# A change to a kernel

A Trainium2 kernel in raw Bass. Each change is traced through the code before it is run; then its result is given, and at the end why.

## The inputs

From the reference program:

~~~python
kernel_name = 'mk_decoder_postln_d1_seqx_r4_1c386c'
~~~

The reference program's inputs, by name, type and shape:

~~~text
x: float32 [16, 256, 256]
ctx_1024: float32 [16, 256, 256]
L0_attn_Wq: float32 [256, 256]
L0_attn_bq: float32 [256]
L0_attn_Wk: float32 [256, 256]
L0_attn_bk: float32 [256]
L0_attn_Wv: float32 [256, 256]
L0_attn_bv: float32 [256]
L0_attn_Wo: float32 [256, 256]
L0_attn_bo: float32 [256]
L0_attn_pos_bias: float32 [16, 1023]
L0_xattn_igate_kernel: float32 [768, 4]
L0_xattn_igate_bias: float32 [4]
L0_xattn_fgate_kernel: float32 [768, 4]
L0_xattn_fgate_bias: float32 [4]
L0_xattn_outnorm_scale: float32 [256]
L0_ffn_w_gate: float32 [1024, 256]
L0_ffn_w_up: float32 [1024, 256]
L0_ffn_w_down: float32 [256, 1024]
~~~

## The kernel

This version passes the check below. Parts that the changes do not touch are left out, as marked.

~~~python
import concourse.bass as bass
import concourse.mybir as mybir
from contextlib import ExitStack
F32 = mybir.dt.float32
BF16 = mybir.dt.bfloat16
ALU = mybir.AluOpType
ACT = mybir.ActivationFunctionType
AX = mybir.AxisListType
B, S, D = 16, 256, 256
NH, DH = 16, 16
XH, XD = 4, 64
FI = 1024
P = 128
TT = S // P
KT = D // P
# ... lines 16 to 19 left out
RING = 8
# ... lines 21 to 27 left out
        self.sem, self.n = sem, per_batch
    def at(self, batch, k):
        return batch * self.n + k
def wait(eng, signal, batch, k):
    value = signal.at(batch, k)
    if isinstance(value, int) and value <= 0:
        return
    eng.wait_ge(signal.sem, value)
def build(nc, x, ctx, Wq, bq, Wk, bk, Wv, bv, Wo, bo, pos_bias, ig_w, ig_b, fg_w, fg_b, norm_w,
          w_gate, w_up, w_down, out):
    es = ExitStack()
    with es:
# ... lines 40 to 43 left out
        ident = sb("ident", [P, P])
# ... lines 45 to 51 left out
        bias = sb("bias", [P, TT, NH, S])
        wqT, wkT, wvT, woT = (sb(n, [P, KT, D]) for n in ("wqT", "wkT", "wvT", "woT"))
# ... lines 54 to 64 left out
        xT = sb("xT", [P, KT, S])
        qk_f = sb("qk_f", [P, 2, KT, S])
# ... lines 67 to 76 left out
        y1 = sb("y1", [P, TT, D])
# ... lines 78 to 82 left out
        x1T = sb("x1T", [P, KT, S])
        attT = x1T
        cx = sb("cx", [P, TT, D + XD])
        cxT = xT
# ... lines 87 to 91 left out
        md = sb("md", [XH, S], BF16)
        ms = sb("ms", [96, S], BF16)
        aT = sb("aT", [P, TT, XH])
        emT = sb("emT", [P, 2, TT, XH])
        dT = sb("dT", [P, 2, 3 * P])
        cT = sb("cT", [P, 2, 3 * P])
        cv = sb("cv", [P, TT, XH, XD + 1])
        nrm = sb("nrm", [P, 8, TT, XH])
        att = sb("att", [P, TT, D])
        hst = sb("hst", [P, TT, XH, 6])
        hmv = sb("hmv", [P, TT, XH, 2])
        y2 = sb("y2", [P, TT, D])
        x2 = sb("x2", [P, TT, D])
        fs = sb("fs", [P, 8, TT])
        xr = sb("xr", [P, TT, D])
        xq = sb("xq", [P, TT, D], BF16)
        xqT = sb("xqT", [P, KT, S], BF16)
# ... lines 109 to 113 left out
        y3 = y1
        ot = hq[:, :, :].rearrange("p t i -> p (t i)").bitcast(F32)[:, 0:TT * D].rearrange("p (t d) -> p t d", t=TT)
        wst = sc[:, :, :, :].rearrange("p r t k -> p (r t k)")
        rows = [th[0:1, 0, 0:D], th[0:1, 0, D:2 * D], th[0:1, 1, 0:D], th[0:1, 1, D:2 * D], y1[0:1, 0, :]]
# ... lines 118 to 132 left out
        pj_q, pj_k, pj_v = sig("pj_q"), sig("pj_k"), sig("pj_v")
        q_f, k_f = sig("q_f"), sig("k_f")
        v_sb = sig("v_sb")
# ... lines 136 to 142 left out
        ott, att_v, attT_ps, attT_sb = sig("ott", 2), sig("att_v", 4), sig("attT_ps"), sig("attT_sb")
        xb_g = sig("xb_g")
        wo_ps, ln1 = sig("wo_ps"), sig("ln1", 7)
        rs_g = [sig(f"rs_g{i}", 2) for i in range(3)]
        c_in = sig("c_in", 16 * TT)
        cxT_ps, cxT_sb, x1T_ps, x1T_sb = sig("cxT_ps"), sig("cxT_sb"), sig("x1T_ps"), sig("x1T_sb")
        gt_ps, gt_a, gt_v, ms_a = sig("gt_ps"), sig("gt_a", 4), sig("gt_v", 9), sig("ms_a")
        am_ps, am_a = sig("am_ps"), sig("am_a", 2)
        ar_ps, qk_ps, d_sb, c_sb, cv_ps, cv_sb = (sig("ar_ps", XH), sig("qk_ps", XH), sig("d_sb", 2 * XH),
                                                 sig("c_sb", XH), sig("cv_ps", XH), sig("cv_sb", XH))
        gn_v, gn_g, ln2, fq_v = sig("gn_v", 31), sig("gn_g", 4), sig("ln2", 6), sig("fq_v", 9)
        xq_ps, xq_sb = sig("xq_ps"), sig("xq_sb")
        g_ps, u_ps, th_a, h_v = sig("g_ps", 4), sig("u_ps", 4), sig("th_a", 4), sig("h_v", 8)
        hs_v, hr_a, hq_v = sig("hs_v", 12), sig("hr_a", 2), sig("hq_v", 2)
        hq_ps, hq_sb = sig("hq_ps", 2), sig("hq_sb", 2)
        y_ps, y_v, ln3 = sig("y_ps", 2), sig("y_v", 2), sig("ln3", 6)
        o_out = sig("o_out", 16)
        passed = {e.engine: sig(f"passed_{n}") for n, e in
# ... lines 161 to 174 stand in the diff
        def bank_of(name):
            return shared[names.index(name) % len(shared)]
        def live(batch):
            return not isinstance(batch, int) or 0 <= batch < B
        def lease(eng, name, b):
            n = names.index(name)
            for back in range(1, 2 * len(uses)):
                it, m = (b, n - back) if back <= n else (b - 1, n - back + len(uses))
                if m < 0:
                    break
                other, behind, freed, k = uses[m]
                if bank_of(other) is bank_of(name) and live(it - behind):
                    wait(eng, freed, it - behind, k)
                    break
            return bank_of(name)
# ... lines 190 to 192 left out
        def iterations(eng, body):
            for b in range(4):
                body(b)
            with eng.Fori(2, B // 2 - 1) as pair:
                body(pair * 2, 0)
                body(pair * 2 + 1, 1)
            for b in range(B - 2, B + 3):
# ... lines 200 to 209 left out
        def _(sp):
# ... lines 211 to 217 left out
            for part, (w, b_) in enumerate(((ig_w, ig_b), (fg_w, fg_b))):
                sp.dma_start(gate_w[:, :, 32 * part:32 * part + XH],
                             w.rearrange("(k p) h -> p k h", p=P)).then_inc(d_small.sem, 16)
                sp.dma_start(gate_b[32 * part:32 * part + XH, :],
                             b_.rearrange("(h a) -> h a", a=1)).then_inc(d_small.sem, 16)
            for half in range(2):
                for t in range(TT):
                    src = bass.AP(tensor=pos_bias.tensor, offset=half * 8 * 1023 + t * P + S - 1 - (S - 1),
                                  ap=[[1, P], [1023, 8], [1, S]])
                    sp.dma_start(bias[:, t, half * 8:half * 8 + 8, :], src).then_inc(d_bias.sem, 16)
# ... lines 228 to 233 left out
            def load_stack(n, par):
                for which, (st_, order) in enumerate(((qs, Q_PARTS), (ks, K_PARTS))):
                    wait(sp, split, n, 4 * which + 4)
                    if which == 0:
                        wait(sp, s_ps, n - 2, NH)
                    for g, part in enumerate(order):
                        dst = st_[par][16 * g:16 * g + 16, :, :].rearrange("r (h m) c -> r h (m c)", m=KT)
                        src = parts[:, part, which, :, :].rearrange("p m c -> p (m c)")
                        sp.dma_start(dst, src).then_inc(stack.sem, 16)
            def body(b, par=None):
                par = b % 2 if par is None else par
# ... lines 245 to 248 left out
                if live(c):
                    wait(sp, cv_ps, c - 1, XH)
                    for t in range(TT):
                        sp.dma_start(cx[:, t, 0:D], ctx[c][t * P:t * P + P, :])\
                            .then_inc(c_in.sem, 16)
                if live(b + 1):
                    load_stack(b + 1, 1 - par)
                if live(b + 2):
                    wait(sp, xb_g, b, 1)
                    wait(sp, pj_xT, b, 1)
                    sp.dma_start(xin[:, par, :, :], x[b + 2].rearrange("(t p) d -> p t d", p=P))\
# ... lines 260 to 262 left out
            wait(sp, o_out, B, 0)
        @block.gpsimd
        def _(pool):
            def step(ins, n):
                ins.then_inc(g_set.sem, 1)
            step(pool.memset(ident[:], 0.0), 1)
# ... lines 269 to 273 left out
            for t in (ident, ident_b):
# ... lines 275 to 286 left out
            step(pool.memset(cx[:], 1.0), 18)
# ... lines 288 to 295 left out
            step(pool.memset(magic[:], MAGIC), n + 1)
            def rstd(which, batch, ready, k):
                wait(pool, ready, batch, k)
                apart(pool)
                pool.tensor_scalar(ve[:, which, :], mv[:, which, :, 1], 1e-5, None, ALU.add)\
                    .then_inc(rs_g[which].sem, 1)
# ... lines 302 to 308 stand in the diff
                    wait(pool, stack, n - 1, 16 * 12)
                    wait(pool, y_ps, n - 4, TT)
                apart(pool)
# ... lines 312 to 317 stand in the diff
                wait(pool, split, n, 4 * which + 3)
                pool.tensor_tensor(parts[:, 2, which, :, :], src, parts[:, 1, which, :, :], ALU.subtract)\
                    .then_inc(split.sem, 1)
            def negated(b, s):
                lin = b * NH + s
                pool.wait_ge(s_mx.sem, TT * (lin + 1))
# ... lines 324 to 326 left out
            def body(b, par=None):
                par = b % 2 if par is None else par
                n, c, f = b + 1, b - 1, b - 2
                for s in range(NH):
# ... lines 331 to 335 left out
                    if live(f) and s == 1:
# ... lines 337 to 340 left out
                        pool.tensor_tensor(nrm[:, 7, :, :], nrm[:, 6, :, :],
                                           minus_half[:, 0:TT * XH].rearrange("p (t h) -> p t h", t=TT), ALU.pow)\
                            .then_inc(gn_g.sem, 1)
                    if live(f) and s == 2:
                        wait(pool, gn_v, f, 31)
                        pool.tensor_tensor(y2[:], y2[:], nw_bc[:, :].unsqueeze(1).to_broadcast([P, TT, D]), ALU.mult)\
                            .then_inc(gn_g.sem, 1)
                        wait(pool, gn_g, f, 3)
# ... lines 349 to 360 stand in the diff
                            pool.wait_ge(v_set.sem, V_BC)
                        wait(pool, x_in, b, 16)
                        pool.tensor_tensor(xb[:], xin[:, par, :, :],
                                           bo_bc[:, :].unsqueeze(1).to_broadcast([P, TT, D]), ALU.add)\
# ... lines 365 to 372 stand in the diff
        @block.tensor
        def _(pe):
            pe.wait_ge(g_set.sem, G_ALL)
            pe.wait_ge(d_w.sem, 16 * 4)
            for k in range(8):
                i, t = k // KT, k % KT
                for o in range(KT):
                    ins = pe.transpose(pb[k][:, o * P:o * P + P],
                                       wst2[:, i * 512 + o * D + t * P:i * 512 + o * D + t * P + P], ident[:])
                ins.then_inc(p_set.sem, 1)
            pe.wait_ge(v_set.sem, V_ROWS)
            for i in range(2):
                ins = pe.matmul(pb[0][:, i * D:i * D + D], ones[0:1, :], rows[2 + i], start=True, stop=True)
            ins.then_inc(p_set.sem, 1)
            pe.matmul(pb[1][:, 0:D], ones[0:1, :], rows[4], start=True, stop=True).then_inc(p_set.sem, 1)
# ... lines 388 to 395 left out
            for k in range(6):
# ... lines 397 to 400 left out
                for j in range(FT):
                    src = tern[w][:, half * FI + j * P:half * FI + j * P + P] if w == 2 else \
                        tern[w][:, j * D + half * P:j * D + half * P + P]
                    ins = pe.transpose(bank[:, j * P:j * P + P], src, ident_b[:])
                ins.then_inc(p_set.sem, 1)
            def transposes(bank, src, idn, ins_sig):
                for kt in range(KT):
                    for t in range(TT):
                        ins = pe.transpose(bank[:, kt * S + t * P:kt * S + t * P + P],
                                           src[:, t, kt * P:kt * P + P], idn)
                ins.then_inc(ins_sig.sem, 1)
            def scores(b, s, par):
# ... lines 413 to 417 left out
                for t in range(TT):
                    ins = pe.matmul(pS[s % 2][:, t * S:t * S + S], qs[par][:, s, t * P:t * P + P],
                                    ks[par][:, s, :], start=True, stop=True)
                ins.then_inc(s_ps.sem, 1)
            def turned(b, s):
# ... lines 423 to 428 left out
                for kt in range(TT):
                    for t in range(TT):
                        ins = pe.transpose(bank[:, kt * S + t * P:kt * S + t * P + P],
                                           sc[:, s % RING, t, kt * P:kt * P + P], ident[:])
                ins.then_inc(t_ps.sem, 1)
            def values(b, g, par):
                G = b * NG + g
                wait(pe, p_sb, b, GH * g + GH)
                if g == 0:
                    wait(pe, v_sb, b, 1)
                if not (isinstance(G, int) and G < 1):
                    pe.wait_ge(o_sb.sem, G)
                for kt in range(TT):
                    for j in range(GH):
                        hd = g * GH + j
                        ins = pe.matmul(pO[32 * j:32 * j + 32, 0:S], va[par][:, kt, hd, :],
                                        pr[:, hd % RING, kt, :], start=(kt == 0), stop=(kt == TT - 1))
                ins.then_inc(o_ps.sem, 1)
            def proj_xT(n, par, bank):
                wait(pe, x_in, n, 16)
                transposes(bank, xin[:, par, :, :], ident[:], pj_xT)
            def proj_t(n, w, bank, done):
                wait(pe, xT_sb, n, 1)
                for m in range(KT):
                    for kt in range(KT):
                        ins = pe.matmul(bank[:, m * S:m * S + S], w[:, kt, m * P:m * P + P], xT[:, kt, :],
                                        start=(kt == 0), stop=(kt == KT - 1))
                ins.then_inc(done.sem, 1)
            def rows_by(lhs, w, bank, done):
                for t in range(TT):
                    for kt in range(KT):
                        ins = pe.matmul(bank[:, t * D:t * D + D], lhs[:, kt, t * P:t * P + P], w[:, kt, :],
                                        start=(kt == 0), stop=(kt == KT - 1))
                ins.then_inc(done.sem, 1)
            def gate_up(f, b, i):
                t, j = i // 2, i % 2
                for w, nm, done in ((wg, "g", g_ps), (wu, "u", u_ps)):
                    bank = lease(pe, f"{nm}{i}", b)
                    if i == 0:
                        wait(pe, xq_sb, f, 1)
                    for kt in range(KT):
                        ins = pe.matmul(bank[:, :], xqT[:, kt, t * P:t * P + P], w[:, kt, j * 512:j * 512 + 512],
                                        start=(kt == 0), stop=(kt == KT - 1))
                    ins.then_inc(done.sem, 1)
            def mem_scores(c, b, hh):
                bank = lease(pe, f"ar{hh}", b)
                if hh == 0:
                    wait(pe, ms_a, c, 1)
                    wait(pe, gt_v, c, 9)
                sel = xhead_sel[0:68, hh, :]
                pe.matmul(bank[:, 0:S], sel, ms[0:68, :], start=True, stop=False, skip_group_check=True)
                pe.matmul(bank[:, S:S + P], sel, ms[0:68, P:S], start=False, stop=False, skip_group_check=True)
                pe.matmul(bank[:, 0:P], ident_b[:], causal[:], start=False, stop=False, skip_group_check=True)
                pe.matmul(bank[:, S:S + P], ident_b[:], causal[:], start=False, stop=True,
                          skip_group_check=True).then_inc(ar_ps.sem, 1)
                bank = lease(pe, f"qk{hh}", b)
                r = slice(64 * (hh % 2), 64 * (hh % 2) + 64)
                pe.matmul(bank[:, 0:S], cxT[r, hh // 2, 0:P], x1T[r, hh // 2, :], start=True, stop=True)
                pe.matmul(bank[:, S:S + P], cxT[r, hh // 2, P:S], x1T[r, hh // 2, P:S], start=True, stop=True)\
                    .then_inc(qk_ps.sem, 1)
            def mem_values(c, b, hh):
                bank = lease(pe, f"cv{hh}", b)
                wait(pe, c_sb, c, hh + 1)
                m = cT[:, hh % 2, :]
                def vo(t):
                    v = cx[:, t, hh * XD:hh * XD + XD]
                    return bass.AP(tensor=v.tensor, offset=v.offset, ap=[list(v.ap[0]), [D - hh * XD, 2], [1, XD]])
                pe.matmul(bank[:, 0:P], m[:, 0:P], vo(0), start=True, stop=True)
                pe.matmul(bank[:, P:S], m[:, P:S], vo(0), start=True, stop=False)
                pe.matmul(bank[:, P:S], m[:, S:S + P], vo(1), start=False, stop=True)\
                    .then_inc(cv_ps.sem, 1)
            def inner_turned(f, b, t):
                bank = lease(pe, f"hq{t}", b)[:, :].bitcast(BF16)
                wait(pe, hq_v, f, t + 1)
                for j in range(FT):
                    ins = pe.transpose(bank[:, j * P:j * P + P], hq[:, t, j * P:j * P + P], ident_b[:])
                ins.then_inc(hq_ps.sem, 1)
            def down(f, b, t):
                bank = lease(pe, f"y{t}", b)
                wait(pe, hq_sb, f, t + 1)
                for j in range(FT):
                    ins = pe.matmul(bank[:, 0:D], hqT[:, t, j, :], wd[:, j, :], start=(j == 0), stop=(j == FT - 1))
                ins.then_inc(y_ps.sem, 1)
            def body(b, par=None):
# ... lines 513 to 518 stand in the diff
                    elif live(n):
                        scores(n, s + LEAD - NH, 1 - par)
                    if live(b):
                        turned(b, s)
                    if s == 1:
                        if live(c):
                            values(c, NG - 1, 1 - par)
                    elif s % GH == 1 and live(b):
                        values(b, s // GH - 1, par)
                    if s == 0:
                        if live(n):
                            proj_xT(n, 1 - par, lease(pe, "xT", b))
                        if live(f):
                            mem_values(f, b, 3)
                    if live(n) and s == 1:
# ... lines 534 to 541 stand in the diff
                            bank = lease(pe, f"ott{t}", b)
# ... lines 543 to 571 stand in the diff
                            pe.matmul(bank[0:64, 0:S], gate_w[:, 2 + kt, :], cxT[:, kt, :], start=(kt == 0), stop=False)
                        wait(pe, x1T_sb, c, 1)
                        for kt in range(KT):
# ... lines 575 to 581 stand in the diff
                        wait(pe, gt_v, c, 5)
                        apart(pe)
# ... lines 584 to 608 stand in the diff
            proj_t(0, wkT, bank_of("k"), pj_k)
            wait(pe, q_f, 0, 1)
            wait(pe, k_f, 0, 1)
            rows_by(xT, wvT, bank_of("v"), pj_v)
            wait(pe, v_sb, 0, 1)
            for s in range(LEAD):
# ... lines 615 to 617 left out
        def _(act):
            def flat(a):
                return a.rearrange("p a b -> p (a b)")
            def negated(b, s):
                act.wait_ge(s_mx.sem, TT * (b * NH + s) + 1)
                act.activation(sc[:, s % RING, 0, :], sc[:, s % RING, 0, :], ACT.Identity,
                               bias=mx[:, s % RING, 0:1], scale=-1.0).then_inc(neg_a.sem, 1)
            def body(b, par=None):
# ... lines 626 to 631 stand in the diff
                            G = b * NG + s // GH - 1
                            if not (isinstance(G, int) and G < 1):
                                act.wait_ge(o_ps.sem, G)
                        act.activation(flat(pr[:, s % RING, :, :]), pT[s % 2][:, :], ACT.Exp, scale=-1.0)\
                            .then_inc(p_sb.sem, 1)
                    if s % GH == 2:
                        bb, g = (c, NG - 1) if s == 2 else (b, s // GH - 1)
                        if live(bb):
# ... lines 640 to 642 left out
                            act.activation(oT[:, g, :], pO[:, 0:S], ACT.Copy).then_inc(o_sb.sem, 1)
# ... lines 644 to 648 left out
                    if live(n):
                        if s == 0:
                            xT_copy(n)
                        if s == 1:
                            q_copy(n)
                        if s == 2:
# ... lines 655 to 680 stand in the diff
                        act.activation(gt[:, :], bank_of("gates")[0:64, 0:S], ACT.Identity, bias=gate_b[:, :])\
                            .then_inc(gt_a.sem, 1)
                        wait(act, gt_a, c, 1)
                        act.activation(sp[r, :], gt[r, :], ACT.Abs).then_inc(gt_a.sem, 1)
                        wait(act, gt_a, c, 2)
# ... lines 686 to 692 stand in the diff
                    if live(c) and s == 11:
                        wait(act, gt_v, c, 8)
                        wait(act, ar_ps, c - 1, XH)
                        act.activation(ms[32:32 + XH, :], md[:, :], ACT.Copy).then_inc(ms_a.sem, 1)
                        wait(act, am_ps, c, 1)
                        wait(act, d_sb, c - 1, 2 * XH)
                        view = bank_of("am")[:, 0:2 * P].rearrange("p (t r) -> p t r", t=TT)
                        act.activation(aT[:, :, :], view[:, :, 0:XH], ACT.Copy).then_inc(am_a.sem, 1)
                        wait(act, gn_v, c - 2, 18)
                        act.activation(emT[:, 1 - par, :, :], view[:, :, 32:32 + XH], ACT.Exp, scale=-1.0)\
                            .then_inc(am_a.sem, 1)
# ... lines 704 to 722 stand in the diff
                wait(act, cv_ps, c, hh + 1)
                if hh == 0:
                    wait(act, gn_v, c - 1, 31)
                act.activation(cv[:, :, hh, :], bank_of(f"cv{hh}")[:, 0:S].rearrange("p (t d) -> p t d", t=TT)
                               [:, :, 0:XD + 1], ACT.Copy).then_inc(cv_sb.sem, 1)
            def xT_copy(n):
                wait(act, pj_xT, n, 1)
                wait(act, pj_v, n - 1, 1)
                wait(act, qk_ps, n - 3, XH)
                act.activation(flat(xT[:, :, :]), bank_of("xT")[:, :], ACT.Copy).then_inc(xT_sb.sem, 1)
            def q_copy(n):
                wait(act, pj_q, n, 1)
                wait(act, split, n - 1, 4)
                for m in range(KT):
                    ins = act.activation(qk_f[:, 0, m, :], bank_of("q")[:, m * S:m * S + S], ACT.Identity,
                                         bias=bqk[:, 0, m:m + 1], scale=DH ** -0.5)
                ins.then_inc(q_f.sem, 1)
            def k_copy(n):
                wait(act, pj_k, n, 1)
                wait(act, split, n - 1, 8)
                for m in range(KT):
                    ins = act.activation(qk_f[:, 1, m, :], bank_of("k")[:, m * S:m * S + S], ACT.Identity,
                                         bias=bqk[:, 1, m:m + 1], scale=1.0)
                ins.then_inc(k_f.sem, 1)
            def gate_tanh(f, i):
                wait(act, g_ps, f, i + 1)
                if i == 0:
                    wait(act, fq_v, f, 9)
                wait(act, h_v, f, 2 * i - 3) if i >= 2 else wait(act, h_v, f - 1, 2 * i + 5)
                act.activation(th[:, i % 2, :], bank_of(f"g{i}")[:, :], ACT.Tanh, scale=fs[:, 5, i // 2:i // 2 + 1])\
                    .then_inc(th_a.sem, 1)
            def scaled(f, t):
                wait(act, hs_v, f, 6 * t + 6)
                act.activation(h[:, t, :], h[:, t, :], ACT.Identity, bias=magic[:, :], scale=hs[:, 4, t:t + 1])\
                    .then_inc(hr_a.sem, 1)
            def inner_copy(f, t):
                wait(act, hq_ps, f, t + 1)
                wait(act, y_ps, f - 1, t + 1)
                wait(act, stack, min(f + 3, B - 1) if isinstance(f, int) else f + 3, 16 * 12)
                act.activation(flat(hqT[:, t, :, :]), bank_of(f"hq{t}")[:, :].bitcast(BF16), ACT.Copy)\
                    .then_inc(hq_sb.sem, 1)
# ... lines 764 to 772 left out
        def _(dve):
# ... lines 774 to 783 left out
            for k in range(8):
                w, kt = (wqT, wkT, wvT, woT)[k // KT], k % KT
                dve.wait_ge(p_set.sem, k + 1)
                if k < 4:
                    step(dve.tensor_copy(w[:, kt, :].rearrange("p (m r h) -> p h m r", m=KT, r=DH),
                                         pb[k][:, 0:D].rearrange("p (h m r) -> p h m r", m=KT, r=DH)))
# ... lines 790 to 836 left out
            def stats(y, which, signal, batch, k0):
                for t in range(TT):
                    dve.bn_stats(st[:, which, t, :], y[:, t, :]).then_inc(signal.sem, 1)
                wait(dve, signal, batch, k0 + 2)
                apart(dve)
                for t in range(TT):
                    dve.bn_aggr(mv[:, which, t, :], st[:, which, t, :]).then_inc(signal.sem, 1)
            def normed(o, y, which, signal, batch):
                wait(dve, rs_g[which], batch, 2)
                for t in range(TT):
                    dve.tensor_scalar(o[:, t, :], y[:, t, :], mv[:, which, t, 0:1], rs[:, which, t:t + 1],
                                      ALU.subtract, ALU.mult).then_inc(signal.sem, 1)
            def v_copy(n, par):
                wait(dve, pj_v, n, 1)
                wait(dve, o_ps, n - 2, NG)
                dve.tensor_tensor(va[par][:, :, :, 0:DH], bank_of("v")[:, :].rearrange("p (t h r) -> p t h r", t=TT, h=NH),
                                  bv_bc[:, :].rearrange("p (h r) -> p h r", h=NH).unsqueeze(1)
                                  .to_broadcast([P, TT, NH, DH]), ALU.add).then_inc(v_sb.sem, 1)
            def head_stats(c, hh):
                wait(dve, cv_sb, c, hh + 1)
                for t in range(TT):
                    dve.bn_stats(hst[:, t, hh, :], cv[:, t, hh, 0:XD]).then_inc(gn_v.sem, 1)
            def head_scale(f, par):
# ... lines 860 to 862 left out
                for t in range(TT):
                    for hh in range(XH):
                        dve.bn_aggr(hmv[:, t, hh, :], hst[:, t, hh, :]).then_inc(gn_v.sem, 1)
                total = cv[:, :, :, XD]
                wait(dve, am_a, f, 2)
                dve.scalar_tensor_tensor(nrm[:, 0, :, :], total, -1.0, total, ALU.mult, ALU.max).then_inc(gn_v.sem, 1)
                v(17)
                dve.tensor_tensor(nrm[:, 1, :, :], nrm[:, 0, :, :], emT[:, par, :, :], ALU.max).then_inc(gn_v.sem, 1)
# ... lines 871 to 879 left out
            def head_norm(f):
# ... lines 881 to 883 left out
                wait(dve, ln2, f - 1, 6)
                apart(dve)
                for t in range(TT):
                    for hh in range(XH):
                        dve.tensor_scalar(y2[:, t, hh * XD:hh * XD + XD], cv[:, t, hh, 0:XD], hmv[:, t, hh, 0:1],
                                          nrm[:, 4, t, hh:hh + 1], ALU.subtract, ALU.mult).then_inc(gn_v.sem, 1)
            def quantised(f):
                v = lambda k: wait(dve, fq_v, f, k)
                wait(dve, ln2, f, 6)
                dve.tensor_reduce(fs[:, 0, :], x2[:], AX.X, ALU.max, apply_absolute_value=True).then_inc(fq_v.sem, 1)
                v(1)
                dve.tensor_scalar(fs[:, 1, :], fs[:, 0, :], 1e-5, None, ALU.max).then_inc(fq_v.sem, 1)
                v(2)
                dve.reciprocal(fs[:, 2, :], fs[:, 1, :]).then_inc(fq_v.sem, 1)
                v(3)
                dve.tensor_scalar(fs[:, 3, :], fs[:, 2, :], 127.0, None, ALU.mult).then_inc(fq_v.sem, 1)
                v(4)
                for t in range(TT):
                    dve.tensor_scalar(xr[:, t, :], x2[:, t, :], fs[:, 3, t:t + 1], MAGIC, ALU.mult, ALU.add)\
                        .then_inc(fq_v.sem, 1)
                v(6)
                wait(dve, xq_ps, f - 1, 1)
                dve.tensor_scalar(xq[:], xr[:], MAGIC, 127.0, ALU.subtract, ALU.min).then_inc(fq_v.sem, 1)
                wait(dve, th_a, f - 1, 4)
                dve.tensor_scalar(fs[:, 5, :], fs[:, 1, :], w_gu[:, 0:1], None, ALU.mult).then_inc(fq_v.sem, 1)
                dve.scalar_tensor_tensor(fs[:, 4, :], fs[:, 1, :], w_gu[:, 1:2], fs[:, 1, :], ALU.mult, ALU.mult)\
                    .then_inc(fq_v.sem, 1)
            def gated(f, i):
# ... lines 912 to 915 left out
                dve.scalar_tensor_tensor(dst, th[:, i % 2, :], 1.0, gb[:, :], ALU.add, ALU.mult).then_inc(h_v.sem, 1)
                wait(dve, h_v, f, 2 * i + 1)
                wait(dve, u_ps, f, i + 1)
                dve.tensor_tensor(dst, dst, ub[:, :], ALU.mult).then_inc(h_v.sem, 1)
            def inner_scale(f, t):
                v = lambda k: wait(dve, hs_v, f, 6 * t + k)
                c_ = lambda k: hs[:, k, t:t + 1]
                wait(dve, h_v, f, 4 * t + 4)
# ... lines 924 to 940 left out
            def ffn_residual(f, t):
                bank = bank_of(f"y{t}")
                wait(dve, y_ps, f, t + 1)
                wait(dve, hs_v, f, 6 * t + 6)
                dve.scalar_tensor_tensor(y3[:, t, :], bank[:, 0:D], hs[:, 5, t:t + 1], x2[:, t, :], ALU.mult, ALU.add)\
                    .then_inc(y_v.sem, 1)
            def mem_weights(c, hh):
                wait(dve, qk_ps, c, hh + 1)
                wait(dve, d_sb, c, 2 * hh + 2)
                wait(dve, cv_ps, c, hh - 1) if hh >= 2 else wait(dve, cv_ps, c - 1, hh + 3)
                dve.scalar_tensor_tensor(cT[:, hh % 2, :], bank_of(f"qk{hh}")[:, 0:3 * P], XD ** -0.5, dT[:, hh % 2, :],
                                         ALU.mult, ALU.mult).then_inc(c_sb.sem, 1)
            def gates(c):
                r, z = slice(32, 32 + XH), slice(0, XH)
                v = lambda k: wait(dve, gt_v, c, k)
                wait(dve, gt_a, c, 4)
                dve.scalar_tensor_tensor(sp[r, :], gt[r, :], 0.0, sp[r, :], ALU.min, ALU.subtract).then_inc(gt_v.sem, 1)
                v(1)
                dve.tensor_tensor_scan(cs[:, :], sp[r, :], zeros[r, :].to_broadcast([XH, S]), 0.0, ALU.add, ALU.add)\
# ... lines 960 to 967 left out
                wait(dve, ar_ps, c - 1, XH)
# ... lines 969 to 975 left out
                dve.tensor_tensor(ms[64:64 + XH, :], mm[:, 1, :], md[:, :], ALU.subtract).then_inc(gt_v.sem, 1)
            def body(b, par=None):
                par = b % 2 if par is None else par
                n, c, f, e = b + 1, b - 1, b - 2, b - 3
                for s in range(NH):
# ... lines 981 to 985 left out
                    if s == 0:
                        if live(f):
                            head_stats(f, 2)
                        if live(e):
                            wait(dve, o_out, e - 1, 16)
                            normed(ot, y3, 2, ln3, e)
                    if live(f) and s == 1:
                        head_stats(f, 3)
# ... lines 994 to 1001 stand in the diff
                            wait(dve, ott, c, t + 1)
                            dve.reciprocal(rec[:, t, :], bank[:, :, DH]).then_inc(att_v.sem, 1)
                            wait(dve, att_v, c, 2 * t + 1)
                            wait(dve, attT_ps, c - 1, 1)
                            dve.tensor_tensor(att[:, t, :].rearrange("p (h r) -> p h r", h=NH), bank[:, :, 0:DH],
                                              rec[:, t, :].unsqueeze(2).to_broadcast([P, NH, DH]), ALU.mult)\
                                .then_inc(att_v.sem, 1)
# ... lines 1009 to 1025 stand in the diff
                        if s == 8:
                            inner_scale(f, 0)
                    if live(c) and s == 9:
                        gates(c)
                    if live(f) and s == 10:
                        inner_quantised(f, 0)
# ... lines 1032 to 1034 left out
                    if live(c) and 12 <= s < 12 + XH:
# ... lines 1036 to 1040 left out
                    if live(f) and s == 15:
                        ffn_residual(f, 1)
                        wait(dve, y_v, f, 2)
                        stats(y3, 2, ln3, f, 0)
            dve.wait_ge(g_set.sem, G_ALL)
            v_copy(0, 0)
# ... lines 1047 to 1054 left out
def kernel(**inputs):
# ... lines 1056 to 1065 left out
    args.append(nc.dram_tensor("out", (B, S, D), _mybir.dt.float32, kind="ExternalOutput").ap())
# ... lines 1067 to 1069 left out
~~~

## The check

Each version is built for the chip and then run in the instruction-level simulator with its race detector on. The run must end, and the outputs must be finite and agree with the reference within bounds. A version can fail by a data race, a semaphore race, a deadlock, NaN or inf, wrong values, a read of memory that it has not written, or a refusal by the build. The simulator fills memory that was never written with NaN and refuses most reads of bytes that still belong to an earlier tile. The race detector takes semaphore waits and drains, with what follows from them, as order. Queue order serves between TensorE's matmuls and transposes, except in the row-tile case below; on another engine it does not order a compute instruction's write after an earlier compute instruction's read, whatever the distance. It also counts as data races, when nothing orders them, two engines on one PSUM bank and 32-partition quadrant, reads included; two matmuls from different row tiles of one tiling mode into one bank and quadrant; and two Pool instructions in which different Q7 cores both read or both write the same 16 partitions, the cores being counted from each operand's start partition. A wait on an engine's compute instruction covers its earlier compute instructions. Most reads of SBUF or PSUM bytes last written under another tensor's name are refused, padding included.

## Change 1, to the kernel above

~~~diff
--- before.py
+++ after.py
@@ -161,14 +161,14 @@
                   (("pe", nc.tensor), ("dve", nc.vector), ("pool", nc.gpsimd))}
         uses = [
             ("xT", -1, xT_sb, 1), ("cv3", 2, cv_sb, 4), ("q", -1, q_f, 1), ("k", -1, k_f, 1),
-            ("v", -1, v_sb, 1), ("ott0", 1, att_v, 2), ("ott1", 1, att_v, 4), ("attT", 1, attT_sb, 1),
-            ("wo", 1, ln1, 1), ("xqT", 2, xq_sb, 1), ("cxT", 1, cxT_sb, 1),
-            ("g0", 2, h_v, 1), ("u0", 2, h_v, 2), ("g1", 2, h_v, 3), ("u1", 2, h_v, 4), ("x1T", 1, x1T_sb, 1),
-            ("gates", 1, gt_a, 1), ("g2", 2, h_v, 5), ("u2", 2, h_v, 6), ("g3", 2, h_v, 7), ("u3", 2, h_v, 8),
+            ("ott0", 1, att_v, 2), ("ott1", 1, att_v, 4), ("v", -1, v_sb, 1), ("attT", 1, attT_sb, 1),
+            ("wo", 1, ln1, 1), ("cxT", 1, cxT_sb, 1), ("xqT", 2, xq_sb, 1), ("x1T", 1, x1T_sb, 1),
+            ("g0", 2, h_v, 1), ("u0", 2, h_v, 2), ("gates", 1, gt_a, 1), ("g1", 2, h_v, 3), ("u1", 2, h_v, 4),
+            ("g2", 2, h_v, 5), ("u2", 2, h_v, 6), ("g3", 2, h_v, 7), ("u3", 2, h_v, 8),
             ("am", 1, am_a, 2), ("hq0", 2, hq_sb, 1),
             ("ar0", 1, d_sb, 2), ("qk0", 1, c_sb, 1), ("y0", 2, y_v, 1),
-            ("ar1", 1, d_sb, 4), ("qk1", 1, c_sb, 2), ("cv0", 1, cv_sb, 1), ("hq1", 2, hq_sb, 2),
-            ("ar2", 1, d_sb, 6), ("qk2", 1, c_sb, 3), ("cv1", 1, cv_sb, 2), ("y1", 2, y_v, 2),
+            ("ar1", 1, d_sb, 4), ("qk1", 1, c_sb, 2), ("hq1", 2, hq_sb, 2), ("cv0", 1, cv_sb, 1),
+            ("ar2", 1, d_sb, 6), ("qk2", 1, c_sb, 3), ("y1", 2, y_v, 2), ("cv1", 1, cv_sb, 2),
             ("ar3", 1, d_sb, 8), ("qk3", 1, c_sb, 4), ("cv2", 1, cv_sb, 3),
         ]
         names = [u[0] for u in uses]
@@ -302,7 +302,7 @@
                 wait(pool, rs_g[which], batch, 1)
                 pool.tensor_tensor(rs[:, which, :], ve[:, which, :], minus_half[:, 0:TT], ALU.pow)\
                     .then_inc(rs_g[which].sem, 1)
-            def splits(n, which):
+            def split_high(n, which):
                 src = qk_f[:, which, :, :]
                 wait(pool, (q_f, k_f)[which], n, 1)
                 if which == 0:
@@ -312,6 +312,8 @@
                 pool.tensor_scalar(parts[:, 0, which, :, :], src, 1.0, 0.0, ALU.mult, ALU.add).then_inc(split.sem, 1)
                 wait(pool, split, n, 4 * which + 1)
                 pool.tensor_tensor(src, src, parts[:, 0, which, :, :], ALU.subtract).then_inc(split.sem, 1)
+            def split_low(n, which):
+                src = qk_f[:, which, :, :]
                 wait(pool, split, n, 4 * which + 2)
                 apart(pool)
                 pool.tensor_scalar(parts[:, 1, which, :, :], src, 1.0, 0.0, ALU.mult, ALU.add).then_inc(split.sem, 1)
@@ -349,12 +351,10 @@
                         pool.tensor_tensor(y2[:], y2[:], x1[:, par, :, :], ALU.add).then_inc(gn_g.sem, 1)
                     if live(f) and s == 4:
                         rstd(1, f, ln2, 4)
-                    if live(n) and s == 3:
-                        splits(n, 0)
-                    if live(n) and s == 4:
-                        splits(n, 1)
-                    if live(c) and s == 6:
+                    if live(c) and s == 5:
                         rstd(0, c, ln1, 5)
+                    if live(n) and 3 <= s < 7:
+                        (split_high, split_low)[(s - 3) % 2](n, (s - 3) // 2)
                     if live(b) and s == 8:
                         wait(pool, ln1, c, 1)
                         if isinstance(b, int) and b == 0:
@@ -365,8 +365,9 @@
                             .then_inc(xb_g.sem, 1)
                     if live(f) and s == 15:
                         rstd(2, f, ln3, 4)
-            splits(0, 0)
-            splits(0, 1)
+            for which in range(2):
+                split_high(0, which)
+                split_low(0, which)
             for s in range(NEG_LEAD):
                 negated(0, s)
             iterations(pool, body)
@@ -513,6 +514,8 @@
                 par = b % 2 if par is None else par
                 n, c, f = b + 1, b - 1, b - 2
                 for s in range(NH):
+                    if live(c) and 12 <= s < 12 + XH:
+                        mem_scores(c, b, s - 12)
                     if s + LEAD < NH:
                         if live(b):
                             scores(b, s + LEAD, par)
@@ -534,8 +537,6 @@
                         proj_t(n, wqT, lease(pe, "q", b), pj_q)
                     if live(n) and s == 2:
                         proj_t(n, wkT, lease(pe, "k", b), pj_k)
-                    if live(n) and s == 3:
-                        rows_by(xT, wvT, lease(pe, "v", b), pj_v)
                     if live(c) and s == 3:
                         wait(pe, o_sb, c, NG)
                         for t in range(TT):
@@ -543,29 +544,31 @@
                             for g in range(NG):
                                 ins = pe.transpose(bank[:, g * P:g * P + P], oT[:, g, t * P:t * P + P], ident[:])
                             ins.then_inc(ott.sem, 1)
-                    if live(c) and s == 5:
+                    if live(n) and s == 4:
+                        rows_by(xT, wvT, lease(pe, "v", b), pj_v)
+                    if live(c) and s == 4:
                         bank = lease(pe, "attT", b)
                         wait(pe, att_v, c, 4)
                         transposes(bank, att[:, :, :], ident[:], attT_ps)
-                    if live(c) and s == 6:
+                    if live(c) and s == 5:
                         bank = lease(pe, "wo", b)
                         wait(pe, attT_sb, c, 1)
                         rows_by(attT, woT, bank, wo_ps)
-                    if live(f) and s == 6:
+                    if live(c) and s == 6:
+                        bank = lease(pe, "cxT", b)
+                        wait(pe, c_in, c, 16 * TT)
+                        transposes(bank, cx[:, :, 0:D], ident[:], cxT_ps)
+                    if live(f) and s == 7:
                         bank = lease(pe, "xqT", b)[:, :].bitcast(BF16)
                         wait(pe, fq_v, f, 9)
                         transposes(bank, xq[:, :, :], ident_b[:], xq_ps)
                     if live(c) and s == 7:
-                        bank = lease(pe, "cxT", b)
-                        wait(pe, c_in, c, 16 * TT)
-                        transposes(bank, cx[:, :, 0:D], ident[:], cxT_ps)
-                    if live(f) and s in (7, 8):
-                        gate_up(f, b, s - 7)
-                    if live(c) and s == 8:
                         bank = lease(pe, "x1T", b)
                         wait(pe, ln1, c, 7)
                         transposes(bank, x1[:, 1 - par, :, :], ident[:], x1T_ps)
-                    if live(c) and s == 9:
+                    if live(f) and s == 7:
+                        gate_up(f, b, 0)
+                    if live(c) and s == 8:
                         bank = lease(pe, "gates", b)
                         wait(pe, cxT_sb, c, 1)
                         for kt in range(KT):
@@ -575,7 +578,7 @@
                             ins = pe.matmul(bank[0:64, 0:S], gate_w[:, kt, :], x1T[:, kt, :], start=False,
                                             stop=(kt == KT - 1))
                         ins.then_inc(gt_ps.sem, 1)
-                    if live(f) and s in (9, 10):
+                    if live(f) and s in (8, 9, 10):
                         gate_up(f, b, s - 7)
                     if live(c) and s == 11:
                         bank = lease(pe, "am", b)
@@ -584,25 +587,12 @@
                         for t in range(TT):
                             ins = pe.transpose(bank[:, t * P:t * P + 64], am[:, t * P:t * P + P], ident[0:64, 0:64])
                         ins.then_inc(am_ps.sem, 1)
-                    if live(f) and s == 11:
-                        inner_turned(f, b, 0)
-                    if live(c) and s == 12:
-                        mem_scores(c, b, 0)
-                    if live(f) and s == 12:
-                        down(f, b, 0)
-                    if live(c) and s == 13:
-                        mem_scores(c, b, 1)
-                        mem_values(c, b, 0)
-                    if live(f) and s == 13:
-                        inner_turned(f, b, 1)
-                    if live(c) and s == 14:
-                        mem_scores(c, b, 2)
-                        mem_values(c, b, 1)
-                    if live(f) and s == 14:
-                        down(f, b, 1)
-                    if live(c) and s == 15:
-                        mem_scores(c, b, 3)
-                        mem_values(c, b, 2)
+                    if live(f) and s in (11, 13):
+                        inner_turned(f, b, (s - 11) // 2)
+                    if live(f) and s in (12, 14):
+                        down(f, b, (s - 12) // 2)
+                    if live(c) and s >= 13:
+                        mem_values(c, b, s - 13)
             pe.wait_ge(v_set.sem, V_ALL)
             proj_xT(0, 0, bank_of("xT"))
             proj_t(0, wqT, bank_of("q"), pj_q)
@@ -626,6 +616,17 @@
                 par = b % 2 if par is None else par
                 n, c, f = b + 1, b - 1, b - 2
                 for s in range(NH):
+                    if live(c) and 12 <= s < 12 + XH:
+                        hh = s - 12
+                        bank = bank_of(f"ar{hh}")
+                        wait(act, ar_ps, c, hh + 1)
+                        if hh == 0:
+                            wait(act, am_a, c, 2)
+                        wait(act, c_sb, c, hh - 1) if hh >= 2 else wait(act, c_sb, c - 1, hh + 3)
+                        act.activation(dT[:, hh % 2, 0:S], bank[:, 0:S], ACT.Exp, bias=aT[:, 0, hh:hh + 1])\
+                            .then_inc(d_sb.sem, 1)
+                        act.activation(dT[:, hh % 2, S:S + P], bank[:, S:S + P], ACT.Exp, bias=aT[:, 1, hh:hh + 1])\
+                            .then_inc(d_sb.sem, 1)
                     if live(b):
                         wait(act, t_ps, b, s + 1)
                         if s % GH == 0:
@@ -655,26 +656,26 @@
                             k_copy(n)
                     if live(f) and s == 0:
                         mem_out(f, 3)
-                    if live(c) and s == 5:
+                    if live(c) and s == 4:
                         wait(act, attT_ps, c, 1)
                         wait(act, qk_ps, c - 1, XH)
                         act.activation(flat(attT[:, :, :]), bank_of("attT")[:, :], ACT.Copy).then_inc(attT_sb.sem, 1)
-                    if live(f) and s == 6:
+                    if live(c) and s == 6:
+                        wait(act, cxT_ps, c, 1)
+                        wait(act, pj_v, n if live(n) else B - 1, 1)
+                        act.activation(flat(cxT[:, :, :]), bank_of("cxT")[:, :], ACT.Copy).then_inc(cxT_sb.sem, 1)
+                    if live(f) and s == 7:
                         wait(act, xq_ps, f, 1)
                         wait(act, u_ps, f - 1, 4)
                         act.activation(flat(xqT[:, :, :]), bank_of("xqT")[:, :].bitcast(BF16)[:, 0:2 * S], ACT.Copy)\
                             .then_inc(xq_sb.sem, 1)
                     if live(c) and s == 7:
-                        wait(act, cxT_ps, c, 1)
-                        wait(act, pj_v, n if live(n) else B - 1, 1)
-                        act.activation(flat(cxT[:, :, :]), bank_of("cxT")[:, :], ACT.Copy).then_inc(cxT_sb.sem, 1)
-                    if live(f) and s in (7, 8):
-                        gate_tanh(f, s - 7)
-                    if live(c) and s == 8:
                         wait(act, x1T_ps, c, 1)
                         wait(act, wo_ps, c, 1)
                         act.activation(flat(x1T[:, :, :]), bank_of("x1T")[:, :], ACT.Copy).then_inc(x1T_sb.sem, 1)
-                    if live(c) and s == 9:
+                    if live(f) and s == 7:
+                        gate_tanh(f, 0)
+                    if live(c) and s == 8:
                         r = slice(32, 32 + XH)
                         wait(act, gt_ps, c, 1)
                         wait(act, gt_v, c - 1, 3)
@@ -686,7 +687,7 @@
                         act.activation(sp[r, :], sp[r, :], ACT.Exp, scale=-1.0).then_inc(gt_a.sem, 1)
                         wait(act, gt_a, c, 3)
                         act.activation(sp[r, :], sp[r, :], ACT.Ln, bias=1.0).then_inc(gt_a.sem, 1)
-                    if live(f) and s in (9, 10):
+                    if live(f) and s in (8, 9, 10):
                         gate_tanh(f, s - 7)
                         if s == 9:
                             scaled(f, 0)
@@ -704,19 +705,8 @@
                     if live(f) and s == 11:
                         inner_copy(f, 0)
                         scaled(f, 1)
-                    if live(c) and 12 <= s < 12 + XH:
-                        hh = s - 12
-                        bank = bank_of(f"ar{hh}")
-                        wait(act, ar_ps, c, hh + 1)
-                        if hh == 0:
-                            wait(act, am_a, c, 2)
-                        wait(act, c_sb, c, hh - 1) if hh >= 2 else wait(act, c_sb, c - 1, hh + 3)
-                        act.activation(dT[:, hh % 2, 0:S], bank[:, 0:S], ACT.Exp, bias=aT[:, 0, hh:hh + 1])\
-                            .then_inc(d_sb.sem, 1)
-                        act.activation(dT[:, hh % 2, S:S + P], bank[:, S:S + P], ACT.Exp, bias=aT[:, 1, hh:hh + 1])\
-                            .then_inc(d_sb.sem, 1)
-                        if hh > 0:
-                            mem_out(c, hh - 1)
+                    if live(c) and s >= 13:
+                        mem_out(c, s - 13)
                     if live(f) and s == 13:
                         inner_copy(f, 1)
             def mem_out(c, hh):
@@ -994,8 +984,6 @@
                         head_scale(f, par)
                     if live(f) and s == 2:
                         head_norm(f)
-                    if live(n) and s == 3:
-                        v_copy(n, 1 - par)
                     if live(c) and s == 3:
                         for t in range(TT):
                             bank = bank_of(f"ott{t}")[:, :].rearrange("p (h r) -> p h r", h=NH)
@@ -1009,17 +997,20 @@
                     if live(f) and s == 4:
                         wait(dve, gn_g, f, 4)
                         stats(y2, 1, ln2, f, 0)
-                    if live(f) and s == 5:
-                        normed(x2, y2, 1, ln2, f)
-                        quantised(f)
-                    if live(c) and s == 6:
+                    if live(n) and s == 4:
+                        v_copy(n, 1 - par)
+                    if live(c) and s == 5:
                         wait(dve, wo_ps, c, 1)
                         wait(dve, xb_g, c, 1)
                         dve.tensor_tensor(y1[:, :, :].rearrange("p t d -> p (t d)"), bank_of("wo")[:, :],
                                           xb[:, :, :].rearrange("p t d -> p (t d)"), ALU.add).then_inc(ln1.sem, 1)
                         wait(dve, ln1, c, 1)
                         stats(y1, 0, ln1, c, 1)
-                    if live(c) and s == 7:
+                    if live(f) and s == 5:
+                        normed(x2, y2, 1, ln2, f)
+                    if live(f) and s == 6:
+                        quantised(f)
+                    if live(c) and s == 6:
                         normed(x1[:, 1 - par, :, :], y1, 0, ln1, c)
                     if live(f) and s in (7, 8, 9, 10):
                         gated(f, s - 7)
~~~

### Trace

1. Hunks in order.
 - `uses`: order changes, so the PSUM bank (`names.index(name) % len(shared)`) of each name that moves changes, and so do some names' predecessors.
 - Pool: `splits` becomes `split_high`/`split_low`, issued at s=3..6; `rstd(0)` moves from s=6 to s=5, ahead of that step's split; the prologue loops over both halves.
 - PE body: `mem_scores` moves to the top of s=12..15; `v` goes from s=3 to s=4, `attT` 5→4, `wo` 6→5, `cxT` 7→6, `xqT` 6→7, `x1T` 8→7, `gates` 9→8; `hq1` now precedes `cv0` and `y1` precedes `cv1`.
 - ACT body: the `dT` exponentials move to the top of s=12..15; the copies move to match; `mem_out` keeps s=13..15.
 - DVE body: `v_copy` 3→4, the ln1 work 6→5, `quantised` 5→6, the x1 `normed` 7→6. DVE code from `gated` onward is untouched.

2. Does the list match the order of leases on PE? By s: xT, cv3 (0); q (1); k (2); ott0, ott1 (3); v, attT (4); wo (5); cxT (6); xqT, x1T, g0, u0 (7); gates, g1, u1 (8); g2, u2 (9); g3, u3 (10); am, hq0 (11); ar0, qk0, y0 (12); ar1, qk1, hq1, cv0 (13); ar2, qk2, y1, cv1 (14); ar3, qk3, cv2 (15). The list reads the same, 37 names, indices 0 to 36.

3. How many shared banks? The definition of `shared` is left out. `pS[s % 2]` and `pT[s % 2]` are each filled with TT*S = 512 fp32, a whole 2 KiB bank, so they take four banks, and `pO` takes a fifth. The Trainium skill's PSUM page gives 8 banks per partition. At most three remain. Two cannot be the count: in the passing list y1 is 33 and qk3 is 35, so qk3 would wait for y1's release in the way that step 8 examines. The count is taken as 3.

4. Prologue: xT index 0 is bank 0, q index 2 is bank 2, k index 3 is bank 0, v index 6 is bank 0. k overwrites xT's bank after `wait(pe, xT_sb, n, 1)` in `proj_t`; v overwrites k's bank after `wait(pe, k_f, 0, 1)`. Both are ordered.

5. Middle leases, predecessor three places back:
 - v(6) waits k(3), `k_f`, ACT s=2.
 - attT(7) waits ott0, `att_v` 2, DVE s=3; wo(8) waits ott1, `att_v` 4.
 - cxT(9) waits v, `v_sb`, DVE s=4; xqT(10) waits attT; x1T(11) waits wo, `ln1` 1, DVE s=5.
 - g0(12) waits cxT, u0(13) xqT, gates(14) x1T, g1(15) g0, u1(16) u0, g2(17) gates.
 Each release is issued at an earlier step, or at the same step on an engine whose earlier work does not need the new lease. For instance g1 needs `h_v` 1 from `gated(f, 0)` at DVE s=7.

6. Moved reads. `cxT = xT`: the ACT copy at s=6 waits `pj_v` of n, which PE issues at s=4. `attT = x1T`: the x1T copy waits `wo_ps`, which PE issues at s=5. The `normed` of x1 waits `rs_g[0]`, produced by Pool at s=5 from `ln1` 5, which DVE issues at s=5 before it. These neither race nor block in the printed lines.

7. The tail at s=12..14, bank = index mod 3:
 - ar0(23) waits u3(20), `h_v` 8, DVE s=10; qk0(24) waits am(21), `am_a` 2, ACT s=11; y0(25) waits hq0(22), `hq_sb` 1.
 - ar1(26) waits ar0, `d_sb` 2, ACT s=12; qk1(27) waits qk0, `c_sb` 1, DVE s=12; hq1(28) waits y0, `y_v` 1; cv0(29) waits ar1, `d_sb` 4.
 - ar2(30) waits qk1, `c_sb` 2; qk2(31) waits hq1, `hq_sb` 2, ACT s=13; y1(32) waits cv0, `cv_sb` 1, ACT `mem_out(c, 0)` at s=13; cv1(33) waits ar2, `d_sb` 6.
 The `y_v` 1 producer sits in left-out lines. The other releases come without needing the waiting lease.

8. s=15: ar3(34) waits qk2(31), `c_sb` 3, DVE s=14. Then qk3(35), bank 2: back=1 is ar3, bank 1; back=2 is cv1, bank 0; back=3 is y1(32), bank 2. With f live, `wait(eng, freed, it - behind, k)` is a wait for `y_v` at f*2+2. Who raises it? `ffn_residual(f, t)` increments `y_v` once per t, and its t=1 call is `if live(f) and s == 15: ffn_residual(f, 1)` on DVE. That stands after the block `if live(c) and 12 <= s < 12 + XH:`. The block's body is left out, but a range of exactly XH steps there is the place for `mem_weights(c, s - 12)`, and no printed line calls it elsewhere.

9. What does `mem_weights(c, 3)` need? `wait(dve, qk_ps, c, hh + 1)` with hh=3 is 4c+4. The fourth increment is on the second qk3 matmul, issued after the `lease` of qk3. So PE stands at `y_v` >= 2f+2; DVE stands at `qk_ps` >= 4c+4, ahead of the `ffn_residual` that would raise `y_v`. Vector instructions issue in queue order, so DVE cannot step past its wait. The cycle is closed.

10. First trip with real numbers. b=0 has neither c nor f live. At b=1, c=0 and f=-1: y1 is skipped by `live(it - behind)` and qk3 falls back to cv0(29), `cv_sb` 1, which comes. At b=2, c=1 and f=0: PE waits `y_v` >= 2 with one increment possible, and DVE waits `qk_ps` >= 8 with seven given. This is inside the unrolled `range(4)`.

11. Why did the earlier list escape? There cv1 was 32 and y1 was 33. qk3(35) waited cv1, `cv_sb` 2, from ACT at s=14, and the wait for `y_v` 2 fell on cv2(36). PE issues cv2 after qk3, so `mem_weights(c, 3)` was already fed. Swapping `y1` and `cv1` moves that wait one lease too early.

12. Other places: the Pool split keeps its chain, since `split_low` waits `4 * which + 2`. The ACT `dT` writes keep `c_sb` waits against reuse and the `am_a` 2 wait. `mem_scores` keeps `ms_a` and `gt_v` waits, whose producers run by s=11. No earlier race shows.

13. Weighing: the circular wait at b=2, s=15 does not depend on timing and comes before any output from that trip's later work. It rests on three shared banks and on `mem_weights` being in the elided DVE block; both follow closely from printed lines. The forecast is that PE and DVE will wait on each other for ever.

Verdict before the run: it deadlocks (chance of passing: 6 in 100).

### Result

The version deadlocked.

~~~text
DeadlockException: Deadlock detected!
simulate(): machine quiescent with 20 timeline(s) still parked — deadlock:
  Core 0: PE waits for DVE, DVE waits for PE.
  The program has branches, so an instruction said to be still to come may never run.
  Core 0: PE is stuck at I-2438 (Matmult, kernel.py:487): y_v (Sem171) is 1 and must be >= 2. DVE I-7301 (TensorScalarPtr, kernel.py:935) would add 1, but comes 10 instructions after I-7289, where DVE is stuck; 14 more instructions would add to it.
  Core 0: DVE is stuck at I-7289 (EventSemaphore, just before kernel.py:823): s_ps (Sem120) is 53 and must be >= 54. PE I-2442 (Matmult, kernel.py:420) would add 1, but comes 3 instructions after I-2438, where PE is stuck; 74 more instructions would add t
~~~

## Trying a fix

Step 8 found PE's side: qk3's lease, b=2, needs `y_v` >= 2 and sees 1. DVE is held earlier than step 9's `qk_ps`: at `s_ps` 53, needing 54, from `scores` after `mem_scores`. The repair must give qk3 a predecessor released before s=15: cv1, by reordering `uses` alone.

~~~diff
--- before.py
+++ after.py
@@ -169,5 +169,5 @@
             ("ar0", 1, d_sb, 2), ("qk0", 1, c_sb, 1), ("y0", 2, y_v, 1),
             ("ar1", 1, d_sb, 4), ("qk1", 1, c_sb, 2), ("hq1", 2, hq_sb, 2), ("cv0", 1, cv_sb, 1),
-            ("ar2", 1, d_sb, 6), ("qk2", 1, c_sb, 3), ("y1", 2, y_v, 2), ("cv1", 1, cv_sb, 2),
+            ("ar2", 1, d_sb, 6), ("qk2", 1, c_sb, 3), ("cv1", 1, cv_sb, 2), ("y1", 2, y_v, 2),
             ("ar3", 1, d_sb, 8), ("qk3", 1, c_sb, 4), ("cv2", 1, cv_sb, 3),
         ]
~~~

qk3(35) then waits cv1(32), `cv_sb` 2, from ACT at s=14, and cv2(36) waits y1(33) after `scores` and qk3 are issued. PE still issues y1 before cv1, against list order, but they hold different banks, so each bank's order stands. y1 waits ar2, `d_sb` 6, from the top of ACT's s=14; cv1 waits cv0. The remaining risk is a race or a wait that this deadlock hid, in later trips or left-out lines. Chance of passing: 86 in 100.

The patched version passed the check.

The pass confirms that the pair's order in `uses` was at fault, and it cures the cycle without adding a wait; it was not run on a chip. It gives up only that line of the change: the `mem_scores` move and the PE order of `down` before `mem_values` stay. "Must give qk3 a predecessor released before s=15" is too strong: any release not behind work that PE has yet to issue would serve.

## Why change 1 failed

The rule comes from the code's `lease`, with queues that issue in order: the release a lease waits for must not sit behind instructions that the waiting queue issues later. The Trainium skill's VectorE queue is strict FIFO, and its page on hangs lists unsatisfiable semaphore waits as a cause. Before the change, cv1 at 32 was qk3's predecessor, and `scores` stood ahead of `mem_scores`. A chip would hang too; not run.

The trace in hindsight. Step 8 decided it: qk3's lease falls on y1, and the message confirms that wait and, with it, the count of three banks in step 3.

Step 9 is false in "DVE stands at `qk_ps` >= 4c+4", and step 10 in "DVE waits `qk_ps` >= 8 with seven given": DVE stood at an earlier wait, for `s_ps`. That wait stands in left-out lines, and the place for `mem_weights`, on which step 9 rests, was also only inferred. Step 13 is false where it rests the circular wait on that place: the reported cycle runs through `s_ps` and does not need it. The trace listed the move of `mem_scores` but never asked what `scores`, now behind it, fed. Whether the `qk_ps` leg alone would close a cycle was not run.

Step 11's account of the earlier order holds, and the patched version passed with that order in the list. Step 2's match between list and PE order no longer holds at y1 and cv1. The code does not need it there, since the two names use different banks and each bank's own order is kept.

To carry over. When a list of bank leases is reordered, recount each lease's predecessor and check that its release does not sit behind work that the waiting queue has yet to issue, including instructions that a moved block now precedes.
